# A change to a kernel

A Trainium2 kernel in raw Bass. Each change is traced through the code before it is run; then its result is given, and at the end why.

## The inputs

The reference program's inputs, by name, type and shape:

~~~text
x: float32 [8, 256, 256]
ctx_1024: float32 [8, 256, 256]
mask_SxS_bc0: bool [256, 256]
mask_BxSxS2_if1: int32 [8, 256, 256]
L0_xattn_Wq: float32 [256, 256]
L0_xattn_bq: float32 [256]
L0_xattn_Wk: float32 [256, 256]
L0_xattn_bk: float32 [256]
L0_xattn_Wv: float32 [256, 256]
L0_xattn_bv: float32 [256]
L0_xattn_gamma: float32 [256]
L0_xattn_beta: float32 [256]
L0_ffn_gate_w: float32 [8, 256]
L0_ffn_experts_gate_up: float32 [8, 704, 256]
L0_ffn_experts_down: float32 [8, 256, 352]
L0_ffn_shared_gate_w: float32 [704, 256]
L0_ffn_shared_up_w: float32 [704, 256]
L0_ffn_shared_down_w: float32 [256, 704]
L0_ffn_shared_expert_gate_w: float32 [1, 256]
L1_xattn_Wq: float32 [256, 256]
L1_xattn_Wk: float32 [256, 256]
L1_xattn_Wv: float32 [256, 256]
L1_xattn_hist_W: float32 [256, 512]
L1_xattn_hist_b: float32 [512]
L1_xattn_hist_ln_g: float32 [512]
L1_xattn_hist_ln_b: float32 [512]
L1_xattn_ctx_W1: float32 [512, 128]
L1_xattn_ctx_b1: float32 [128]
L1_xattn_ctx_W2: float32 [128, 1]
L1_xattn_ctx_b2: float32 [1]
L1_xattn_kg_W1: float32 [512, 256]
L1_xattn_kg_b1: float32 [256]
L1_xattn_kg_ln_g: float32 [256]
L1_xattn_kg_ln_b: float32 [256]
L1_xattn_kg_W2: float32 [256, 144]
L1_xattn_kg_b2: float32 [144]
L1_xattn_proj_W: float32 [256, 256]
L1_xattn_proj_b: float32 [256]
L1_ffn_Wg: float32 [256, 8]
L1_ffn_bg: float32 [8]
L1_ffn_W1: float32 [8, 256, 1024]
L1_ffn_b1: float32 [8, 1024]
L1_ffn_W2: float32 [8, 1024, 256]
L1_ffn_b2: float32 [8, 256]
L2_xattn_Wq: float32 [256, 256]
L2_xattn_bq: float32 [256]
L2_xattn_Wk: float32 [256, 256]
L2_xattn_bk: float32 [256]
L2_xattn_Wv: float32 [256, 256]
L2_xattn_bv: float32 [256]
L2_ffn_router_w0: float32 [256, 32]
L2_ffn_wg0: float32 [32, 256, 128]
L2_ffn_wu0: float32 [32, 256, 128]
L2_ffn_wd0: float32 [32, 128, 256]
L2_ffn_router_w1: float32 [256, 32]
L2_ffn_wg1: float32 [32, 256, 128]
L2_ffn_wu1: float32 [32, 256, 128]
L2_ffn_wd1: float32 [32, 128, 256]
L3_xattn_Wq: float32 [256, 256]
L3_xattn_bq: float32 [256]
L3_xattn_Wk: float32 [256, 256]
L3_xattn_bk: float32 [256]
L3_xattn_Wv: float32 [256, 256]
L3_xattn_bv: float32 [256]
L3_xattn_Wo: float32 [256, 256]
L3_xattn_bo: float32 [256]
L3_ffn_w_router: float32 [256, 32]
L3_ffn_w_gate: float32 [32, 256, 256]
L3_ffn_w_up: float32 [32, 256, 256]
L3_ffn_w_down: float32 [32, 256, 256]
~~~

## The kernel

This version passes the check below. Parts that the changes do not touch are left out, as marked.

~~~python
from contextlib import ExitStack
import concourse.bass as bass
from concourse import mybir
F32 = mybir.dt.float32
BF16 = mybir.dt.bfloat16
I32 = mybir.dt.int32
U32 = mybir.dt.uint32
U8 = mybir.dt.uint8
ALU = mybir.AluOpType
ACT = mybir.ActivationFunctionType
X = mybir.AxisListType.X
P = 128
B, SEQ, D = 8, 256, 256
TILES = B * SEQ // P
DC = D // P
# ... lines 16 to 20 left out
LN_EPS = 1e-5
TAPS = 3
MOST_TILES = 64
class Steps:
    def __init__(self, engine, semaphore):
        self.engine, self.semaphore, self.n = engine, semaphore, 0
# ... lines 27 to 30 left out
class Core:
    def __init__(self, nc, whole):
        self.nc, self.whole = nc, whole
    def keep(self, name, shape, dtype=F32):
        return self.whole.enter_context(self.nc.sbuf_tensor(name, shape, dtype))
class Stage:
    def __init__(self, core, name):
        self.core, self.name, self.nc = core, name, core.nc
        self.stack = ExitStack()
        self.sems = []
    def __enter__(self):
        return self
    def __exit__(self, *error):
        self.stack.__exit__(*error)
        if error[0] is None:
            self.nc.clear_and_free_semaphores(self.sems)
            self.nc.all_engine_barrier()
    def sb(self, name, shape, dtype=F32):
        return self.stack.enter_context(self.nc.sbuf_tensor(f"{self.name}_{name}", shape, dtype))
    def psum(self, name, shape, dtype=F32):
        return self.stack.enter_context(self.nc.psum_tensor(f"{self.name}_{name}", shape, dtype))
    def sem(self, name):
        self.sems.append(self.nc.alloc_semaphore(f"{self.name}_{name}"))
        return self.sems[-1]
    def block(self):
        return self.stack.enter_context(self.nc.Block())
def dyn(index, size=P):
    return bass.ds(index * size, size)
def row_statistics(v, steps, src, st, mean, rstd, work, stats_done, var_ready, std_ready):
    with v.Fori(0, TILES // 8) as i:
        for p in range(8):
            v.bn_stats(st[:, 8 * i + p, :], src[:, 8 * i + p, :]).then_inc(stats_done, 1)
# ... lines 63 to 72 left out
    v.wait_ge(std_ready, 1)
    steps.done(v.reciprocal(rstd[:, :], work[:, 4, :]))
def norm_stage(core, name, x, xn, xnT, ident, router=None, logits=None):
    nc = core.nc
    with Stage(core, name) as s:
        st = s.sb("st", [P, TILES, 6])
        mean = s.sb("mean", [P, TILES])
        rstd = s.sb("rstd", [P, TILES])
        work = s.sb("work", [P, 5, TILES])
        row = s.sb("row", [P, 4, D])
        ps_t = s.psum("ps_t", [P, 2, 512])
        stats_done, var_ready, std_ready = s.sem("stats_done"), s.sem("var_ready"), s.sem("std_ready")
        own = s.sem("own")
        row_ready, row_copied = s.sem("row_ready"), [s.sem(f"row_copied{p}") for p in range(4)]
        turned, tile_free = s.sem("turned"), s.sem("tile_free")
        if router is not None:
            E = router.shape[1] // DC
            w = s.sb("router", [P, DC, E])
            colT = s.sb("colT", [P, 4, DC, P])
            ps_l = s.psum("ps_l", [P, TILES, E])
            w_loaded, col_ready, logits_ready = s.sem("w_loaded"), s.sem("col_ready"), s.sem("logits_ready")
        block = s.block()
        @block.sync
        def _(sp):
            if router is not None:
                sp.dma_start(w[:, :, :], router.rearrange("p (c e) -> p c e", c=DC)).then_inc(w_loaded, 16)
        @block.vector
        def _(v):
            steps = Steps(v, own)
            row_statistics(v, steps, x, st, mean, rstd, work, stats_done, var_ready, std_ready)
            with v.Fori(0, TILES // 4) as i:
                for p in range(4):
                    t = 4 * i + p
                    v.wait_ge(turned, t + 1)
                    v.wait_ge(row_copied[p], i + 1)
                    v.tensor_scalar(row[:, p, :], x[:, t, :], mean[:, bass.ds(t, 1)], rstd[:, bass.ds(t, 1)],
                                    ALU.subtract, ALU.mult).then_inc(row_ready, 1)
            if router is not None:
                v.wait_ge(logits_ready, TILES + 4)
                v.tensor_copy(logits[:, :, 0:E], ps_l[:, :, :])
        @block.gpsimd
        def _(pool):
            for copied in row_copied:
                pool.sem_inc(copied, 1)
            with pool.Fori(0, TILES // 4) as i:
                for p in (0, 2):
                    t = 4 * i + p
                    pool.wait_ge(row_ready, t + 1)
                    pool.tensor_copy(xn[:, t, :], row[:, p, :]).then_inc(row_copied[p], 1)
        @block.scalar
        def _(act):
            act.sem_inc(tile_free, 2)
            act.wait_ge(var_ready, 1)
            act.activation(work[:, 4, :], work[:, 3, :], ACT.Sqrt).then_inc(std_ready, 1)
            with act.Fori(0, TILES // 4) as i:
                for p in range(4):
                    t = 4 * i + p
                    if p % 2:
                        act.wait_ge(row_ready, t + 1)
                        act.copy(xn[:, t, :], row[:, p, :]).then_inc(row_copied[p], 1)
                    act.wait_ge(turned, t + 5)
                    tile_T = ps_t[:, p % 2, 0:D].rearrange("p (c n) -> p c n", c=DC)
                    if router is not None:
                        act.wait_ge(logits_ready, t + 1)
                        act.copy(colT[:, p, :, :], tile_T).then_inc(col_ready, 1)
                    act.copy(xnT[:, :, dyn(t)], tile_T).then_inc(tile_free, 1)
        @block.tensor
        def _(pe):
            pe.sem_inc(turned, 4)
            if router is not None:
                pe.sem_inc(logits_ready, 4)
                pe.wait_ge(w_loaded, 16)
            def turn(i, p):
                t = 4 * i + p
                pe.wait_ge(row_ready, t + 1)
                pe.wait_ge(tile_free, t + 1)
                for c in range(DC):
                    last = pe.transpose(ps_t[:, p % 2, c * P:(c + 1) * P], row[:, p, c * P:(c + 1) * P], ident[:, :])
                last.then_inc(turned, 1)
            def route(i, p):
                t = 4 * i + p
                pe.wait_ge(col_ready, t + 1)
                for c in range(DC):
                    last = pe.matmul(ps_l[:, t, :], colT[:, p, c, :], w[:, c, :],
                                     start=(c == 0), stop=(c == DC - 1), skip_group_check=True)
                last.then_inc(logits_ready, 1)
            with pe.Fori(0, TILES // 4) as i:
                for step in range(5):
                    if step < 4:
# ... lines 162 to 167 stand in the diff
    with Stage(core, name) as s:
        w = s.sb("w", [P, W3 + 2 * DC + D])
        wq, wk, wv = (w[:, n * DC * D:(n + 1) * DC * D].rearrange("p (c n) -> p c n", c=DC) for n in range(3))
        bq, bk, bv = w[:, W3:W3 + DC], w[:, W3 + DC:W3 + 2 * DC], w[0:1, W3 + 2 * DC:]
        ctx = s.sb("ctx", [P, 2, DC, SEQ])
        qT, kT, vv = s.sb("qT", [P, DC, SEQ]), s.sb("kT", [P, DC, SEQ]), s.sb("v", [P, QC, D])
        probs, probsT = s.sb("probs", [P, QC, SEQ]), s.sb("probsT", [P, QC, SEQ])
        warm = s.sb("warm", [P, 1])
        negmax, total, inv = s.sb("negmax", [P, QC]), s.sb("total", [P, QC]), s.sb("inv", [P, QC])
        ps_q, ps_k, ps_v, ps_s, ps_pT, ps_o = (s.psum(n, [P, 2, D]) for n in
# ... lines 178 to 181 left out
        turned, probsT_ready, mixed, added, own = (s.sem(n) for n in
                                                   ("turned", "probsT_ready", "mixed", "added", "own"))
        block = s.block()
        @block.sync
        def _(sp):
            sp.dma_start(w[:, :], w_dram).then_inc(w_loaded, 16)
            with sp.Fori(0, B // 2) as i:
                for p in range(2):
                    b = 2 * i + p
                    sp.wait_ge(projected, 3 * b + 3)
                    sp.dma_start(ctx[:, p, :, :].rearrange("p c n -> p (c n)"), ctxT[dyn(b), :])\
                        .then_inc(ctx_loaded[p], 16)
        @block.tensor
        def _(pe):
            pe.sem_inc(projected, 6)
            pe.wait_ge(w_loaded, 16)
            with pe.Fori(0, B // 2) as i:
                for p in range(2):
                    b = 2 * i + p
                    for oc in range(DC):
                        for c in range(DC):
                            last = pe.matmul(ps_q[:, oc, :], wq[:, c, oc * P:(oc + 1) * P],
                                             xnT[:, c, dyn(b, SEQ)], start=(c == 0), stop=(c == DC - 1))
# ... lines 205 to 229 left out
                    last.then_inc(turned, 1)
                    pe.wait_ge(probsT_ready, b + 1)
                    pe.wait_ge(v_ready, b + 1)
                    pe.wait_ge(added, b + 1)
# ... lines 234 to 239 left out
        def _(act):
            act.activation(warm[:, :], ones[:, 0:1], ACT.Exp)
            with act.Fori(0, B) as b:
# ... lines 243 to 247 left out
                act.wait_ge(added, b + 1)
                act.copy(vv[:, :, :], ps_v[:, :, :]).then_inc(v_ready, 1)
# ... lines 250 to 255 left out
        def _(v):
            steps = Steps(v, own)
            v.sem_inc(added, 1)
            with v.Fori(0, B) as b:
# ... lines 260 to 265 left out
                v.wait_ge(turned, b + 1)
# ... lines 267 to 273 left out
                last.then_inc(added, 1)
def post_norm_stage(core, name, x, r, gain_bias):
    with Stage(core, name) as s:
        st, mean, rstd = s.sb("st", [P, TILES, 6]), s.sb("mean", [P, TILES]), s.sb("rstd", [P, TILES])
        work = s.sb("work", [P, 5, TILES])
        row = s.sb("row", [P, 4, D])
        gb = s.sb("gb", [P, 2, D])
        stats_done, var_ready, std_ready = s.sem("stats_done"), s.sem("var_ready"), s.sem("std_ready")
        own, gb_loaded, normed = s.sem("own"), s.sem("gb_loaded"), s.sem("normed")
        scaled, row_free = s.sem("scaled"), s.sem("row_free")
        block = s.block()
        @block.sync
        def _(sp):
            sp.dma_start(gb[:, :, :], gain_bias.rearrange("(o a) n -> o a n", o=1).to_broadcast([P, 2, D]))\
                .then_inc(gb_loaded, 16)
        @block.scalar
        def _(act):
            act.wait_ge(var_ready, 1)
            act.activation(work[:, 4, :], work[:, 3, :], ACT.Sqrt).then_inc(std_ready, 1)
        @block.gpsimd
        def _(pool):
            pool.sem_inc(row_free, 4)
            pool.wait_ge(gb_loaded, 16)
            with pool.Fori(0, TILES // 4) as i:
                for p in range(4):
                    t = 4 * i + p
                    pool.wait_ge(scaled, t + 1)
                    pool.tensor_tensor(row[:, p, :], row[:, p, :], gb[:, 1, :], ALU.add).then_inc(normed, 1)
                    pool.wait_ge(normed, t + 1)
                    pool.tensor_tensor(x[:, t, :], x[:, t, :], row[:, p, :], ALU.add).then_inc(row_free, 1)
            pool.wait_ge(row_free, TILES + 4)
        @block.vector
        def _(v):
# ... lines 307 to 310 left out
            with v.Fori(0, TILES // 4) as i:
                for p in range(4):
# ... lines 313 to 317 left out
                    v.tensor_tensor(row[:, p, :], row[:, p, :], gb[:, 0, :], ALU.mult).then_inc(scaled, 1)
class Tables:
    def __init__(self, core, most_tiles):
        self.row_iota = core.keep("row_iota", [P, P])
        self.column = core.keep("column", [P, 1])
        self.before = core.keep("before", [P, P])
        self.token_id = {1: core.keep("token_id1", [P, TILES]), 2: core.keep("token_id2", [P, TILES * 2])}
        self.zeros = core.keep("zeros", [P, 64])
        self.token_of = core.keep("token_of", [P, most_tiles], U32)
        self.weights_of = core.keep("weights_of", [P, most_tiles], U32)
        self.slot_of = core.keep("slot_of", [P, TILES * 2], U32)
        self.coef = core.keep("coef", [P, TILES * 2])
def route_stage(core, name, lg, E, K, NT, tb, ones, xn, xn_dram, bias=None, capacity=None, factor=1.0):
    NK = TILES * K
    with Stage(core, name) as s:
# ... lines 333 to 356 left out
            bias_sb = s.sb("bias", [P, E])
        block = s.block()
        @block.sync
        def _(sp):
            if bias is not None:
                sp.dma_start(bias_sb[:, :], bias.to_broadcast([P, E])).then_inc(bias_loaded, 16)
            if xn_dram is not None:
                sp.dma_start(xn_dram.rearrange("(t p) d -> p t d", p=P), xn[:, :, :]).then_inc(xn_stored, 16)
                sp.wait_ge(xn_stored, 16)
        @block.scalar
        def _(act):
            act.wait_ge(shifted, 2)
            act.activation(ex[:, :, :], ex[:, :, :], ACT.Exp).then_inc(exped, 1)
            act.activation(ek[:, :, :], ek[:, :, :], ACT.Exp).then_inc(exped, 1)
        @block.tensor
        def _(pe):
# ... lines 373 to 379 left out
            with pe.Fori(0, NK // 4) as i:
                for p in range(4):
                    pe.wait_ge(perm_ready, 4 * i + p + 1)
                    pe.matmul(out, lane_hot[:, p, :], tile_hot[:, p, :], start=False, stop=False,
                              skip_group_check=True).then_inc(perm_used, 1)
            pe.matmul(out, ones[:, :], tb.zeros[:, 0:NT], start=False, stop=True,
                      skip_group_check=True).then_inc(perm_used, 1)
        @block.vector
        def _(v):
# ... lines 389 to 417 left out
            coef = tb.coef[:, 0:NK].rearrange("p (t k) -> p t k", k=K)
# ... lines 419 to 482 left out
def experts_stage(core, name, NT, rows, chunks, w_dram, tb, xn_dram, y_dram, ident, ones, biased=False, ahead=8):
    F = sum(chunks)
# ... lines 485 to 487 left out
    with Stage(core, name) as s:
# ... lines 489 to 491 left out
        warm = s.sb("warm", [P, 1])
# ... lines 493 to 501 left out
        stored = [s.sem(f"stored{p}") for p in range(2)]
        ix_ready, ix_passed, w_passed = s.sem("ix_ready"), s.sem("ix_passed"), s.sem("w_passed")
        turned, xT_ready = s.sem("turned"), s.sem("xT_ready")
        gu_ready, silu_ready, h_ready = s.sem("gu_ready"), s.sem("silu_ready"), s.sem("h_ready")
        y_ready, y_copied = s.sem("y_ready"), s.sem("y_copied")
        block = s.block()
# ... lines 508 to 514 left out
        def _(pool):
            with pool.Fori(0, NT // ahead) as i:
                for u in range(ahead):
                    j = ahead * i + u
                    pool.wait_ge(y_ready, j + 1)
                    pool.tensor_copy(x_ix[:, u, :], tb.token_of[:, bass.ds(j, 1)]).then_inc(ix_ready, 1)
                    pool.wait_ge(ix_ready, j + 1)
                    pool.sem_inc(ix_passed, 1)
                    pool.indirect_dma_start(xg[:, u, :], None, xn_dram,
                                            bass.IndirectOffsetOnAxis(ap=x_ix[:, u, :], axis=0))\
                        .then_inc(x_in[u], 16)
        @block.tensor
        def _(pe):
            pe.sem_inc(y_ready, ahead)
            def turn_rows(i, u):
# ... lines 530 to 532 left out
                last.then_inc(turned, 1)
# ... lines 534 to 567 left out
        def _(act):
# ... lines 569 to 571 left out
            def copy_rows(i, u):
                act.wait_ge(turned, ahead * i + u + 1)
                act.copy(xT[:, u % 2, :, :], ps_x[:, u % 2, 0:D].rearrange("p (c n) -> p c n", c=DC))\
                    .then_inc(xT_ready, 1)
            def nonlinear(i, u):
                p, j = u % 2, ahead * i + u
                act.wait_ge(gu_ready, j + 1)
                if biased:
                    act.wait_ge(y_ready, j + ahead - 1)
                    for c in range(NF):
                        last = act.activation(h[:, p, c, :], ps_g[:, p, c * P:c * P + rows], ACT.Silu,
                                              bias=b1(u, c))
# ... lines 584 to 596 left out
        def _(v):
# ... lines 598 to 607 left out
            def copy_out(i, u):
                v.wait_ge(y_ready, ahead * i + u + 1 + ahead)
                v.wait_ge(stored[u % 2], 16 * (ahead // 2 * i + u // 2 + 1))
                v.tensor_copy(y[0:rows, u % 2, :], ps_y[0:rows, u % 2, 0:D]).then_inc(y_copied, 1)
# ... lines 612 to 618 left out
        def _(sp):
            for p in range(2):
                sp.sem_inc(stored[p], 16)
            def load_weights(i, u):
# ... lines 623 to 625 left out
                row = sp.value_load(tb.weights_of[0:1, bass.ds(j, 1)], min_val=0, max_val=w_dram.shape[0] - P)
                sp.dma_start(w[:, u, :], w_dram[bass.ds(row, P), :]).then_inc(w_in[u], 16)
            def store(i, u):
                j = ahead * i + u
                sp.wait_ge(y_copied, j + 3)
                sp.dma_start(y_dram[dyn(j, rows), :], y[0:rows, u % 2, :]).then_inc(stored[u % 2], 16)
            for u in range(ahead):
                load_weights(0, u)
            with sp.Fori(1, NT // ahead) as i:
                for u in range(ahead):
                    load_weights(i, u)
                    store(i - 1, u)
            for u in range(ahead):
                store(NT // ahead - 1, u)
            for p in range(2):
                sp.wait_ge(stored[p], 16 * (NT // 2 + 1))
def combine_stage(core, name, K, tb, y_dram, x, xn=None):
    with Stage(core, name) as s:
        yg = s.sb("yg", [P, 4, K, D])
        ix = s.sb("ix", [P, 4, K], U32)
        y_in = [[s.sem(f"y_in{p}{k}") for k in range(K)] for p in range(4)]
        ix_ready, ix_passed, used, own = s.sem("ix_ready"), s.sem("ix_passed"), s.sem("used"), s.sem("own")
        block = s.block()
        @block.gpsimd
        def _(pool):
            with pool.Fori(0, TILES // 4) as i:
                for p in range(4):
                    t = 4 * i + p
                    pool.wait_ge(used, t + 1)
                    pool.tensor_copy(ix[:, p, :], tb.slot_of[:, dyn(t, K)]).then_inc(ix_ready, 1)
                    pool.wait_ge(ix_ready, t + 1)
                    pool.sem_inc(ix_passed, 1)
                    for k in range(K):
                        pool.indirect_dma_start(yg[:, p, k, :], None, y_dram,
                                                bass.IndirectOffsetOnAxis(ap=ix[:, p, k:k + 1], axis=0))\
                            .then_inc(y_in[p][k], 16)
        @block.vector
        def _(v):
            v.sem_inc(used, 4)
            if xn is not None:
                v.tensor_tensor(x[:, :, :], x[:, :, :], xn[:, :, :], ALU.add).then_inc(own, 1)
                v.wait_ge(own, 1)
            first = 1 if xn is not None else 0
            with v.Fori(0, TILES // 4) as i:
                for p in range(4):
                    t = 4 * i + p
                    for k in range(K):
                        v.wait_ge(y_in[p][k], 16 * (i + 1))
                        if k == K - 1:
                            if K == 2:
                                v.wait_ge(own, first + t + 1)
                            v.scalar_tensor_tensor(x[:, t, :], yg[:, p, k, :], tb.coef[:, bass.ds(t * K + k, 1)],
                                                   x[:, t, :], ALU.mult, ALU.add).then_inc(used, 1)
# ... lines 679 to 684 stand in the diff
    NF = len(chunks)
    BANKS = NF // 2
    def bank_parts(n):
        return ((P, 2 * n, 2 * n + 2),) if chunks[2 * n + 1] == P else ((P, 2 * n, 2 * n + 1),
                                                                       (chunks[-1], 2 * n + 1, 2 * n + 2))
    with Stage(core, name) as s:
        w = s.sb("w", [P, w_dram.shape[1]])
        gate_w = w[:, 0:DC * F].rearrange("p (c f) -> p c f", c=DC)
# ... lines 693 to 695 left out
        share, warm = s.sb("share", [P, TILES]), s.sb("warm", [P, 1])
        ps_g, ps_u, ps_y = (s.psum(n, [P, m, 256]) for n, m in (("ps_g", NF), ("ps_u", NF), ("ps_y", 2)))
        w_loaded, share_ready, gu_ready, silu_ready = (s.sem(n) for n in
                                                       ("w_loaded", "share_ready", "gu_ready", "silu_ready"))
        h_ready, y_ready, added = s.sem("h_ready"), s.sem("y_ready"), s.sem("added")
        block = s.block()
        @block.sync
        def _(sp):
            sp.dma_start(w[:, :], w_dram).then_inc(w_loaded, 16)
        @block.tensor
        def _(pe):
            pe.wait_ge(w_loaded, 16)
            with pe.Fori(0, B) as b:
                for j, m in enumerate(chunks):
                    for ps, wt in ((ps_g, gate_w), (ps_u, up_w)):
                        for c in range(DC):
                            last = pe.matmul(ps[0:m, j, :], wt[:, c, j * P:j * P + m], xnT[:, c, dyn(b, SEQ)],
# ... lines 713 to 716 left out
                pe.wait_ge(added, b + 1)
# ... lines 718 to 723 left out
        def _(act):
            act.wait_ge(w_loaded, 16)
            act.activation(share[:, :], gate_logit, ACT.Sigmoid).then_inc(share_ready, 1)
            act.activation(warm[:, :], w[:, 0:1], ACT.Silu)
            with act.Fori(0, B) as b:
                for n in range(BANKS):
                    act.wait_ge(gu_ready, b * BANKS + n + 1)
                    for m, j0, j1 in bank_parts(n):
                        last = act.activation(silu[0:m, j0:j1, :], ps_g[0:m, j0:j1, :], ACT.Silu)
                    last.then_inc(silu_ready, 1)
        @block.vector
        def _(v):
            v.sem_inc(added, 1)
            v.wait_ge(share_ready, 1)
            with v.Fori(0, B) as b:
# ... lines 739 to 749 left out
                last.then_inc(added, 1)
def project_stage(core, name, x, mixed, w_dram, ident, ones):
    with Stage(core, name) as s:
        w = s.sb("w", [P, DC * D + D])
        row, rowT = s.sb("row", [P, 4, D]), s.sb("rowT", [P, 2, DC, P])
        ps_t, ps_y = s.psum("ps_t", [P, 2, 512]), s.psum("ps_y", [P, 2, 512])
        w_loaded, row_ready, turned, rowT_ready, summed, added = (
            s.sem(n) for n in ("w_loaded", "row_ready", "turned", "rowT_ready", "summed", "added"))
        block = s.block()
        @block.sync
        def _(sp):
            sp.dma_start(w[:, :], w_dram).then_inc(w_loaded, 16)
        @block.gpsimd
        def _(pool):
            with pool.Fori(0, TILES // 4) as i:
                for p in range(4):
                    pool.wait_ge(turned, 4 * i + p + 1)
                    pool.tensor_copy(row[:, p, :], mixed[:, 4 * i + p, :]).then_inc(row_ready, 1)
        @block.scalar
        def _(act):
            with act.Fori(0, TILES // 4) as i:
                for p in range(4):
                    act.wait_ge(turned, 4 * i + p + 5)
                    act.wait_ge(added, 4 * i + p + 1)
                    act.copy(rowT[:, p % 2, :, :], ps_t[:, p % 2, 0:D].rearrange("p (c n) -> p c n", c=DC))\
                        .then_inc(rowT_ready, 1)
        @block.tensor
        def _(pe):
            pe.sem_inc(turned, 4)
            pe.sem_inc(rowT_ready, 2)
            pe.wait_ge(w_loaded, 16)
            def turn(i, p):
                pe.wait_ge(row_ready, 4 * i + p + 1)
                pe.wait_ge(rowT_ready, 4 * i + p + 1)
                for c in range(DC):
                    last = pe.transpose(ps_t[:, p % 2, c * P:(c + 1) * P], row[:, p, c * P:(c + 1) * P], ident[:, :])
                last.then_inc(turned, 1)
# ... lines 787 to 799 left out
        def _(v):
            v.sem_inc(added, 2)
            with v.Fori(0, TILES // 2) as i:
                for p in range(2):
                    t = 2 * i + p
                    v.wait_ge(summed, t + 1)
                    v.tensor_tensor(x[:, t, :], x[:, t, :], ps_y[:, p, 0:D], ALU.add).then_inc(added, 1)
def context_kernels_stage(core, name, ctxT, a, ident, ones, tb, kernels):
    C, A1, T9 = 2 * D, P, HEADS * TAPS * TAPS
    CC = C // P
    with Stage(core, name) as s:
# ... lines 811 to 818 left out
        st = s.sb("st", [P, TILES, 6])
        mean, rstd, work = s.sb("mean", [P, TILES]), s.sb("rstd", [P, TILES]), s.sb("work", [P, 5, TILES])
        row = s.sb("row", [P, 4, C])
# ... lines 822 to 835 left out
        hidden, copied, measured = s.sem("hidden"), s.sem("copied"), s.sem("measured")
        var_ready, std_ready, own, pool_own = (s.sem(n) for n in ("var_ready", "std_ready", "own", "pool_own"))
        normed, scaled, gelued, turned = (s.sem(n) for n in ("normed", "scaled", "gelued", "turned"))
# ... lines 839 to 841 left out
        warm = s.sb("warm", [P, 1])
        def tiles(engine, parts):
            with engine.Fori(0, TILES // 4) as i:
                for step in range(4 + len(parts) - 1):
                    for lag, part in enumerate(parts):
                        if part and 0 <= step - lag < 4:
                            part(4 * i + step - lag, 2 * i + (step - lag) // 2, step - lag)
        block = s.block()
# ... lines 850 to 854 left out
        def _(sp):
            for to, of in ((hist, a["hist"]), (w1, a["ctx_net"]), (kg1, a["kg1"]), (kg2, a["kg2"])):
                sp.dma_start(to[:, :], of).then_inc(loaded, 16)
            for to, of, n in ((gb, a["hist_gb"], C), (kg_gb, a["kg_gb"], D)):
                sp.dma_start(to[:, :, :], of.rearrange("(o a) n -> o a n", o=1).to_broadcast([P, 2, n]))\
                    .then_inc(loaded, 16)
            with sp.Fori(0, B // 2) as i:
                for p in range(2):
                    sp.wait_ge(hidden, 2 * (2 * i + p) + 2)
                    sp.dma_start(ctx[:, p, :, :].rearrange("p c n -> p (c n)"), ctxT[dyn(2 * i + p), :])\
                        .then_inc(ctx_in[p], 16)
        @block.tensor
        def _(pe):
            pe.sem_inc(hidden, 4)
            pe.sem_inc(turned, 4)
# ... lines 870 to 872 left out
            with pe.Fori(0, B // 2) as i:
                for p in range(2):
                    pe.wait_ge(ctx_in[p], 16 * (i + 1))
                    for q in range(QC):
                        t = 2 * (2 * i + p) + q
                        pe.wait_ge(copied, t + 1)
                        pe.wait_ge(measured, t + 1)
# ... lines 880 to 884 left out
            def turn(t, b, u):
                pe.wait_ge(gelued, t + 1)
                pe.wait_ge(rowT_ready, t + 1)
                for c in range(CC):
                    last = pe.transpose(ps_b[:, u % 2, c * P:(c + 1) * P], row[:, u, c * P:(c + 1) * P], ident[:, :])
                last.then_inc(turned, 1)
# ... lines 891 to 930 left out
            for b in range(B):
                bank = (ps_a[:, 1], ps_b[:, 1], ps_c[:, 1])[b // 3]
                last = pe.matmul(bank[:, (b % 3) * T9:(b % 3 + 1) * T9], pick[:, b, :],
                                 taps[:, :, :].rearrange("b h t -> b (h t)"), start=True, stop=True,
                                 skip_group_check=True)
            last.then_inc(relay, 1)
        @block.gpsimd
        def _(pool):
            pool.memset(w_cols[:, :, :], 0.0)
            pool.memset(pick[:, :, :], 1.0).then_inc(pool_own, 1)
            pool.wait_ge(pool_own, 1)
            pool.affine_select(out=pick[:, :, :], in_=pick[:, :, :], compare_op=ALU.is_equal, fill=0.0, base=0,
                               pattern=[[-1, B], [0, P]], channel_multiplier=1).then_inc(pool_own, 1)
            pool.wait_ge(loaded, 96)
            def add_bias(t, b, u):
                pool.wait_ge(scaled, t + 1)
                pool.tensor_tensor(row[:, u, :], row[:, u, :], gb[:, 1, :], ALU.add).then_inc(normed, 1)
            tiles(pool, (add_bias,))
        @block.scalar
        def _(act):
# ... lines 951 to 954 left out
            with act.Fori(0, TILES // 2) as i:
                for p in range(2):
                    t = 2 * i + p
                    act.wait_ge(hidden, t + 5)
                    act.wait_ge(measured, t + 3)
                    act.copy(z[:, t, :], ps_a[:, p, :]).then_inc(copied, 1)
            act.wait_ge(var_ready, 1)
            act.activation(work[:, 4, :], work[:, 3, :], ACT.Sqrt).then_inc(std_ready, 1)
            act.activation(warm[:, :], ones[:, 0:1], ACT.Gelu)
            def nonlinear(t, b, u):
                act.wait_ge(normed, t + 1)
                act.activation(row[:, u, :], row[:, u, :], ACT.Gelu).then_inc(gelued, 1)
                act.wait_ge(gelued, t + 1)
                act.copy(z[:, t, :], row[:, u, :]).then_inc(z_kept, 1)
            def first_layer(t, b, u):
                act.wait_ge(a1_summed, t + 3)
                act.wait_ge(weighed, t + 1)
                act.activation(a1[:, u % 2, :], ps_c[:, u % 2, 0:P], ACT.Gelu, bias=b1).then_inc(a1_ready, 1)
# ... lines 973 to 976 left out
            act.activation(k_work[:, 5:6], k_work[:, 4:5], ACT.Sqrt).then_inc(relay, 1)
# ... lines 978 to 982 left out
        def _(v):
            steps = Steps(v, own)
            v.sem_inc(measured, 2)
# ... lines 986 to 988 left out
            with v.Fori(0, TILES // 2) as i:
                for p in range(2):
                    t = 2 * i + p
                    v.wait_ge(hidden, t + 5)
                    v.bn_stats(st[:, t, :], ps_a[:, p, :]).then_inc(measured, 1)
            v.wait_ge(measured, TILES + 2)
# ... lines 995 to 1003 left out
            v.wait_ge(std_ready, 1)
# ... lines 1005 to 1007 left out
            def normalise(t, b, u):
                v.wait_ge(turned, t + 1)
# ... lines 1010 to 1013 left out
                v.tensor_tensor(row[:, u, :], row[:, u, :], gb[:, 0, :], ALU.mult).then_inc(scaled, 1)
# ... lines 1015 to 1077 left out
PIECES = 3
PRODUCTS = ((0, 0), (1, 0), (2, 0), (0, 1), (1, 1), (0, 2))
STACK = len(PRODUCTS) * HD
# ... lines 1081 to 1084 left out
def split_heads_stage(core, name, mode, xnT, ctxT, w_dram, dst, ident, ident16, ones, piece_rows,
# ... lines 1086 to 1090 left out
    with Stage(core, name) as s:
# ... lines 1092 to 1105 left out
        warm = s.sb("warm", [P, 1])
# ... lines 1107 to 1117 left out
        pieces_ready, scored, maxed, max_split, max_turned, rows_ready = (
# ... lines 1119 to 1126 left out
        block = s.block()
# ... lines 1128 to 1208 left out
        def _(pool):
            pool.memset(vv[:, :, :, :, HD + 1:VW], 0.0)
            pool.memset(vv[:, :, :, :, HD:HD + 1], 1.0)
            pool.memset(max_pieces[:, PIECES * HALF * QC:], 0.0).then_inc(constants, 1)
            for u in range(SPLIT_BY_DVE, ROUNDS):
                split(pool, u)
        @block.tensor
        def _(pe):
# ... lines 1217 to 1241 left out
            def score(u, h):
# ... lines 1243 to 1250 left out
                if masking:
                    pe.matmul(out, ident16[:, :], mask_add[:, 0, b % 2, :], start=True, stop=False,
                              skip_group_check=True)
# ... lines 1254 to 1262 left out
            def scoreT(u, h):
# ... lines 1264 to 1271 left out
                rows = STACK + PIECES
                if masking:
                    pe.matmul(out, ident16[:, :], mask_add[:, 1, b % 2, :], start=True, stop=False,
                              skip_group_check=True)
# ... lines 1276 to 1450 left out
def conv_heads_stage(core, name, xnT, w_dram, dst, ident, ident16, ones, mask, kernels, piece_rows):
# ... lines 1452 to 1456 left out
    with Stage(core, name) as s:
# ... lines 1458 to 1474 left out
        warm = s.sb("warm", [P, 1])
        ps_s, ps_c, ps_t = (s.psum(n, [P, 2, 512]) for n in ("ps_s", "ps_c", "ps_t"))
# ... lines 1477 to 1485 left out
        maxed, exped, turned, probsT_ready, mixed, taken, own = (
            s.sem(n) for n in ("maxed", "exped", "turned", "probsT_ready", "mixed", "taken", "own"))
        stacked = [s.sem(f"stacked{r}") for r in range(SLOTS)]
        block = s.block()
        def heads(i, r, lags):
            for h in range(HALF):
                for lag, step in lags:
                    H = HALF * r + h - lag
# ... lines 1494 to 1497 left out
        def _(sp):
            sp.dma_start(w[:, :], w_dram).then_inc(w_loaded, 16)
            sp.dma_start(ctx[:, :, :], xnT[:, :, 0:SEQ]).then_inc(ctx_loaded, 16)
# ... lines 1501 to 1525 left out
            def context(b):
                sp.wait_ge(v_projected, 2 * b)
                passed()
                sp.dma_start(ctx[:, :, :], xnT[:, :, dyn(b, SEQ)]).then_inc(ctx_loaded, 16)
# ... lines 1530 to 1548 left out
        def _(pe):
# ... lines 1550 to 1597 left out
            def turn(i, H):
                h, n = H % HALF, ALL * i + H
                pe.wait_ge(exped, n + 3)
                pe.wait_ge(probsT_ready, n + 1)
                for kc in range(QC):
                    for qc in range(QC):
                        last = pe.transpose(ps_t[:, h % 2, kc * SEQ + qc * P:kc * SEQ + (qc + 1) * P],
                                            probs[:, h % 2, qc, kc * P:(kc + 1) * P], ident[:, :])
                last.then_inc(turned, 1)
# ... lines 1607 to 1641 left out
        def _(act):
# ... lines 1643 to 1646 left out
            def place_values(i, r):
# ... lines 1648 to 1651 left out
                act.copy(vv[:, r, :, :], ps_p[:, 0:QC * P].rearrange("p (t n) -> p t n", t=QC)).then_inc(v_placed, 1)
            def exponential(i, H):
                r, h, n = H // HALF, H % HALF, ALL * i + H
                act.wait_ge(maxed, n + 1)
                act.wait_ge(turned, n + 1)
                for qc in range(QC):
                    last = act.activation(probs[:, h % 2, qc, :], ps_c[:, h % 2, qc * SEQ:(qc + 1) * SEQ], ACT.Exp,
                                          bias=negmax[:, h % 2, qc:qc + 1], accum_out=total[:, r % 2, h, qc:qc + 1])
                last.then_inc(exped, 1)
            def copy_turned(i, H):
                h, n = H % HALF, ALL * i + H
                act.wait_ge(turned, n + 3)
# ... lines 1664 to 1704 left out
        def _(v):
# ... lines 1706 to 1765 left out
            def finish(i, r):
                u, p, b = SLOTS * i + r, r % 2, 2 * i + r // 2
                v.wait_ge(mixed, HALF * (u + 1) + 2)
                steps.done(v.reciprocal(inv[:, :, :], total[:, p, :, :]))
# ... lines 1770 to 1788 left out
            steps.n = first + per_loop * (LOOPS - 2)
            loop(LOOPS - 1, 1)
            row_max(LOOPS - 1, ALL - 1)
            finish(LOOPS - 1, SLOTS - 1)
def build(nc, ins, outs, stages=99):
    i = ins
    with ExitStack() as whole:
        core = Core(nc, whole)
        x = core.keep("x", [P, TILES, D])
# ... lines 1798 to 1803 stand in the diff
        tb = Tables(core, MOST_TILES)
        xn_dram = nc.dram_tensor("xn_rows", (TILES * P, D), F32).ap()
        y_dram = nc.dram_tensor("y_rows", (MOST_TILES * P, D), F32).ap()
        piece_rows = nc.dram_tensor("piece_rows", (2, 2, PIECES, HD, HALF, SEQ), BF16).ap()
        x_rows = i["x"].rearrange("(t p) d -> p t d", p=P)
        with Stage(core, "load") as s:
            x_loaded, zeroed = s.sem("x_loaded"), s.sem("zeroed")
            block = s.block()
            @block.sync
            def _(sp):
                sp.dma_start(x[:, :, :], x_rows).then_inc(x_loaded, 16)
                sp.wait_ge(x_loaded, 16)
# ... lines 1816 to 1821 stand in the diff
                pool.iota(tb.column[:, :], [[0, 1]], base=0, channel_multiplier=1,
                          allow_small_or_imprecise_dtypes=True)
                for k in (1, 2):
                    pool.iota(tb.token_id[k][:, :].rearrange("p (t k) -> p t k", k=k), [[P, TILES], [0, k]],
                              base=0, channel_multiplier=1, allow_small_or_imprecise_dtypes=True)
                pool.memset(tb.before[:, :], 1.0).then_inc(zeroed, 1)
                pool.memset(ident16[:, :], 0.0)
                pool.memset(ident[:, :], 0.0).then_inc(zeroed, 1)
                pool.wait_ge(zeroed, 2)
                pool.affine_select(out=tb.before[:, :], in_=tb.before[:, :], compare_op=ALU.is_gt, fill=0.0,
                                   base=0, pattern=[[1, P]], channel_multiplier=-1)
                for eye in (ident, ident16):
                    pool.affine_select(out=eye[:, :], in_=eye[:, :], compare_op=ALU.not_equal, fill=1.0,
                                       base=0, pattern=[[-1, P]], channel_multiplier=1)
        norm_stage(core, "norm0", x, xn, xnT, ident)
        single_head_stage(core, "attn0", xn, xnT, i["ctxT"], i["w0"], ident, ones)
        post_norm_stage(core, "post0", x, xn, i["gb0"])
        norm_stage(core, "norm0f", x, xn, xnT, ident, i["router0"], logits)
        NT = TILES * 2 + 8
        route_stage(core, "route0", logits[:, :, 0:8], 8, 2, NT, tb, ones, xn, xn_dram)
        experts_stage(core, "experts0", NT, P, [128, 128, 96], i["experts0"], tb, xn_dram, y_dram, ident, ones)
        shared_stage(core, "shared0", xnT, logits[:, :, 8], i["shared0"], x)
        combine_stage(core, "combine0", 2, tb, y_dram[0:NT * P, :], x)
        kernels = core.keep("kernels", [P, B * HEADS * TAPS * TAPS])
        context_kernels_stage(core, "kernels1", i["ctxT"], i, ident, ones, tb, kernels)
        norm_stage(core, "norm1", x, xn, xnT, ident)
        conv_heads_stage(core, "heads1", xnT, i["heads1"], xn, ident, ident16, ones, i["mask1"],
                         kernels, piece_rows)
        project_stage(core, "proj1", x, xn, i["proj1"], ident, ones)
        norm_stage(core, "norm1f", x, xn, xnT, ident, i["router1"], logits)
        NT = TILES + 8
# ... lines 1853 to 1860 stand in the diff
        NT = TILES * 2 + 32
        for n in range(2):
# ... lines 1863 to 1884 stand in the diff
def _in_partition_0(row):
    import numpy as np
    out = np.zeros((P, row.size), row.dtype)
    out[0] = row.reshape(-1)
    return out
def _layouts(a):
    import numpy as np
    cat = lambda *parts: np.ascontiguousarray(np.concatenate(parts, axis=1))
# ... lines 1893 to 1899 left out
    def expert_rows(gate, up, down):
        E, _, F = gate.shape
        NF = -(-F // P)
        parts = [m.reshape(E, DC, P, F).transpose(0, 2, 1, 3).reshape(E, P, DC * F)
                 for m in (gate, up) if m is not None]
        full = np.zeros((E, NF * P, D), down.dtype)
        full[:, :F] = down
        parts.append(full.reshape(E, NF, P, D).transpose(0, 2, 1, 3).reshape(E, P, NF * D))
        return np.concatenate(parts, axis=2).reshape(E * P, -1)
    swap = lambda m: np.swapaxes(m, -1, -2)
    I = g("L0_ffn_experts_down").shape[2]
# ... lines 1911 to 1919 left out
    o["experts1"] = np.concatenate([w1, b1, b2], axis=2).reshape(8 * P, -1)
# ... lines 1921 to 1963 left out
~~~

## The check

Each version is built for the chip and then run in the instruction-level simulator with its race detector on. The run must end, and the outputs must be finite and agree with the reference within bounds. A version can fail by a data race, a semaphore race, a deadlock, NaN or inf, wrong values, a read of memory that it has not written, or a refusal by the build. The simulator fills memory that was never written with NaN and refuses most reads of bytes that still belong to an earlier tile.

## Change 1, to the kernel above

~~~diff
--- before.py
+++ after.py
@@ -162,6 +162,60 @@
                         turn(i, step)
                     if step >= 1 and router is not None:
                         route(i, step - 1)
+class RowNorm:
+    def __init__(self, s, name, src, xn, xnT, ident, eps, group, ps_t, router=None, ps_l=None):
+        self.src, self.xn, self.xnT, self.ident, self.eps = src, xn, xnT, ident, eps
+        self.group, self.ps_t, self.router, self.ps_l = group, ps_t, router, ps_l
+        self.st, self.mv = s.sb(f"{name}_st", [P, TILES, 6]), s.sb(f"{name}_mv", [P, TILES, 2])
+        self.std, self.rstd, self.shift = (s.sb(f"{name}_{n}", [P, TILES]) for n in ("std", "rstd", "shift"))
+        self.measured, self.aggregated, self.std_ready, self.inverted, self.scaled = (
+            s.sem(f"{name}_{n}") for n in ("measured", "aggregated", "std_ready", "inverted", "scaled"))
+        self.rows_ready, self.turned, self.columns_ready, self.routed = (
+            s.sem(f"{name}_{n}") for n in ("rows_ready", "turned", "columns_ready", "routed"))
+    def tiles(self, g):
+        return slice(self.group * g, self.group * (g + 1))
+    def statistics(self, v, t):
+        v.bn_stats(self.st[:, t, :], self.src[:, t, :]).then_inc(self.measured, 1)
+    def aggregate(self, v, g):
+        v.wait_ge(self.measured, self.group * (g + 1))
+        for t in range(self.group * g, self.group * (g + 1)):
+            last = v.bn_aggr(self.mv[:, t, :], self.st[:, t, :])
+        last.then_inc(self.aggregated, 1)
+    def deviation(self, act, g):
+        act.wait_ge(self.aggregated, g + 1)
+        act.activation(self.std[:, self.tiles(g)], self.mv[:, self.tiles(g), 1], ACT.Sqrt, bias=self.eps)\
+            .then_inc(self.std_ready, 1)
+    def scales(self, v, g):
+        v.wait_ge(self.std_ready, g + 1)
+        v.reciprocal(self.rstd[:, self.tiles(g)], self.std[:, self.tiles(g)]).then_inc(self.inverted, 1)
+        v.wait_ge(self.inverted, g + 1)
+        v.scalar_tensor_tensor(self.shift[:, self.tiles(g)], self.mv[:, self.tiles(g), 0], -1.0,
+                               self.rstd[:, self.tiles(g)], ALU.mult, ALU.mult).then_inc(self.scaled, 1)
+    def row(self, act, t):
+        act.wait_ge(self.scaled, t // self.group + 1)
+        act.activation(self.xn[:, t, :], self.src[:, t, :], ACT.Identity, bias=self.shift[:, t:t + 1],
+                       scale=self.rstd[:, t:t + 1]).then_inc(self.rows_ready, 1)
+    def turn(self, pe, k, bank):
+        pe.wait_ge(self.rows_ready, 2 * k + 2)
+        for c in range(DC):
+            for t in (2 * k, 2 * k + 1):
+                last = pe.transpose(self.ps_t[:, bank, c * SEQ + (t % 2) * P:c * SEQ + (t % 2 + 1) * P],
+                                    self.xn[:, t, c * P:(c + 1) * P], self.ident[:, :])
+        last.then_inc(self.turned, 1)
+    def columns(self, act, k, bank):
+        act.wait_ge(self.turned, k + 1)
+        act.copy(self.xnT[:, :, k * SEQ:(k + 1) * SEQ],
+                 self.ps_t[:, bank, :].rearrange("p (c n) -> p c n", c=DC)).then_inc(self.columns_ready, 1)
+    def route(self, pe, t):
+        pe.wait_ge(self.columns_ready, t // 2 + 1)
+        for c in range(DC):
+            last = pe.matmul(self.ps_l[:, t, :], self.xnT[:, c, t * P:(t + 1) * P], self.router[:, c, :],
+                             start=(c == 0), stop=(c == DC - 1), skip_group_check=True)
+        last.then_inc(self.routed, 1)
+    def keep_logits(self, v, logits):
+        E = self.router.shape[2]
+        v.wait_ge(self.routed, TILES)
+        v.tensor_copy(logits[:, :, 0:E], self.ps_l[:, :, :])
 def single_head_stage(core, name, xn, xnT, ctxT, w_dram, ident, ones):
     nc = core.nc
     W3 = 3 * DC * D
@@ -679,6 +733,87 @@
                         else:
                             v.scalar_tensor_tensor(x[:, t, :], yg[:, p, k, :], tb.coef[:, bass.ds(t * K + k, 1)],
                                                    x[:, t, :], ALU.mult, ALU.add).then_inc(own, 1)
+def combine_norm_stage(core, name, K, tb, y_dram, x, xn, xnT, ident, eps):
+    GT, DEEP = 4, 8
+    with Stage(core, name) as s:
+        yg = s.sb("yg", [P, DEEP, K, D])
+        warm = s.sb("warm", [P, 1])
+        ps_n = s.psum("ps_n", [P, 2, 512])
+        norm = RowNorm(s, "norm", x, xn, xnT, ident, eps, GT, ps_n)
+        y_in = [[s.sem(f"y_in{p}{k}") for k in range(K)] for p in range(DEEP)]
+        first_added, added = s.sem("first_added"), s.sem("added")
+        block = s.block()
+        @block.gpsimd
+        def _(pool):
+            for t in range(TILES):
+                if t >= DEEP:
+                    pool.wait_ge(added, t - DEEP + 1)
+                for k in range(K):
+                    pool.indirect_dma_start(yg[:, t % DEEP, k, :], None, y_dram,
+                                            bass.IndirectOffsetOnAxis(ap=tb.slot_of[:, t * K + k:t * K + k + 1], axis=0))\
+                        .then_inc(y_in[t % DEEP][k], 16)
+        @block.vector
+        def _(v):
+            for t in range(TILES + 2):
+                if t < TILES:
+                    for k in range(K):
+                        v.wait_ge(y_in[t % DEEP][k], 16 * (t // DEEP + 1))
+                        if k > 0:
+                            v.wait_ge(first_added, t + 1)
+                        v.scalar_tensor_tensor(x[:, t, :], yg[:, t % DEEP, k, :], tb.coef[:, t * K + k:t * K + k + 1],
+                                               x[:, t, :], ALU.mult, ALU.add)\
+                            .then_inc(added if k == K - 1 else first_added, 1)
+                    v.wait_ge(added, t + 1)
+                    norm.statistics(v, t)
+                    if t % GT == GT - 1:
+                        norm.aggregate(v, t // GT)
+                if t >= GT and t % GT == 1:
+                    norm.scales(v, (t - GT) // GT)
+        @block.scalar
+        def _(act):
+            act.activation(warm[:, :], eps, ACT.Sqrt)
+            for g in range(TILES // GT):
+                norm.deviation(act, g)
+                for t in range(GT * g, GT * (g + 1)):
+                    norm.row(act, t)
+                for k in (2 * g, 2 * g + 1):
+                    norm.columns(act, k, k % 2)
+        @block.tensor
+        def _(pe):
+            for k in range(TILES // 2):
+                if k >= 2:
+                    pe.wait_ge(norm.columns_ready, k - 1)
+                norm.turn(pe, k, k % 2)
+def combine_store_stage(core, name, tb, y_dram, x, xn, out):
+    GT = 4
+    with Stage(core, name) as s:
+        yg = s.sb("yg", [P, TILES, D])
+        y_in = [s.sem(f"y_in{t}") for t in range(TILES)]
+        added, stored, residual = s.sem("added"), s.sem("stored"), s.sem("residual")
+        block = s.block()
+        @block.gpsimd
+        def _(pool):
+            for t in range(TILES):
+                pool.indirect_dma_start(yg[:, t, :], None, y_dram,
+                                        bass.IndirectOffsetOnAxis(ap=tb.slot_of[:, t:t + 1], axis=0))\
+                    .then_inc(y_in[t], 16)
+        @block.vector
+        def _(v):
+            for g in range(TILES // GT):
+                v.tensor_tensor(x[:, GT * g:GT * (g + 1), :], x[:, GT * g:GT * (g + 1), :],
+                                xn[:, GT * g:GT * (g + 1), :], ALU.add).then_inc(residual, 1)
+                v.wait_ge(residual, g + 1)
+                for t in range(GT * g, GT * (g + 1)):
+                    v.wait_ge(y_in[t], 16)
+                    v.scalar_tensor_tensor(x[:, t, :], yg[:, t, :], tb.coef[:, t:t + 1], x[:, t, :],
+                                           ALU.mult, ALU.add).then_inc(added, 1)
+        @block.sync
+        def _(sp):
+            rows = out.rearrange("(t p) d -> p t d", p=P)
+            for g in range(TILES // GT):
+                sp.wait_ge(added, GT * (g + 1))
+                sp.dma_start(rows[:, GT * g:GT * (g + 1), :], x[:, GT * g:GT * (g + 1), :]).then_inc(stored, 16)
+            sp.wait_ge(stored, 16 * (TILES // GT))
 def shared_stage(core, name, xnT, gate_logit, w_dram, x):
     F = 704
     chunks = [P] * (F // P) + [F % P]
@@ -1798,6 +1933,7 @@
         xn = core.keep("xn", [P, TILES, D])
         xnT = core.keep("xnT", [P, DC, TILES * P])
         ident = core.keep("ident", [P, P])
+        eps = core.keep("eps", [P, 1])
         ones = core.keep("ones", [P, P])
         ident16 = core.keep("ident16", [P, P], BF16)
         logits = core.keep("logits", [P, TILES, 64])
@@ -1816,6 +1952,7 @@
             @block.gpsimd
             def _(pool):
                 pool.memset(ones[:, :], 1.0)
+                pool.memset(eps[:, :], LN_EPS)
                 pool.memset(tb.zeros[:, :], 0.0)
                 pool.iota(tb.row_iota[:, :], [[1, P]], base=0, channel_multiplier=0,
                           allow_small_or_imprecise_dtypes=True)
@@ -1853,8 +1990,7 @@
         route_stage(core, "route1", logits[:, :, 0:8], 8, 1, NT, tb, ones, xn, xn_dram, bias=i["router_bias1"])
         experts_stage(core, "experts1", NT, P, [P] * 8, i["experts1"], tb, xn_dram, y_dram, ident, ones,
                       biased=True, ahead=4)
-        combine_stage(core, "combine1", 1, tb, y_dram[0:NT * P, :], x)
-        norm_stage(core, "norm2", x, xn, xnT, ident)
+        combine_norm_stage(core, "combine1", 1, tb, y_dram[0:NT * P, :], x, xn, xnT, ident, eps[:, 0:1])
         split_heads_stage(core, "heads2", MASKED, xnT, i["ctxT"], i["heads2"], x, ident, ident16, ones,
                           piece_rows, mask=i["mask2"])
         norm_stage(core, "norm2f", x, xn, xnT, ident, i["router2"], logits)
@@ -1863,22 +1999,16 @@
             route_stage(core, f"route2_{n}", logits[:, :, 32 * n:32 * n + 32], 32, 2, NT, tb, ones, xn,
                         None if n else xn_dram, factor=0.5)
             experts_stage(core, f"experts2_{n}", NT, P, [P], i[f"experts2_{n}"], tb, xn_dram, y_dram, ident, ones)
-            combine_stage(core, f"combine2_{n}", 2, tb, y_dram[0:NT * P, :], x)
-        norm_stage(core, "norm3", x, xn, xnT, ident)
+            if n == 0:
+                combine_stage(core, f"combine2_{n}", 2, tb, y_dram[0:NT * P, :], x)
+        combine_norm_stage(core, "combine2_1", 2, tb, y_dram[0:NT * P, :], x, xn, xnT, ident, eps[:, 0:1])
         split_heads_stage(core, "heads3", PLAIN, xnT, i["ctxT"], i["heads3"], xn, ident, ident16, ones, piece_rows)
         project_stage(core, "proj3", x, xn, i["proj3"], ident, ones)
         norm_stage(core, "norm3f", x, xn, xnT, ident, i["router3"], logits)
         CAP = -(-5 * TILES * P // (4 * 32))
         route_stage(core, "route3", logits[:, :, 0:32], 32, 1, 32, tb, ones, xn, xn_dram, capacity=CAP)
         experts_stage(core, "experts3", 32, CAP, [P, P], i["experts3"], tb, xn_dram, y_dram, ident, ones)
-        combine_stage(core, "combine3", 1, tb, y_dram[0:32 * CAP, :], x, xn)
-        with Stage(core, "store") as s:
-            stored = s.sem("stored")
-            block = s.block()
-            @block.sync
-            def _(sp):
-                sp.dma_start(outs.rearrange("(t p) d -> p t d", p=P), x[:, :, :]).then_inc(stored, 16)
-                sp.wait_ge(stored, 16)
+        combine_store_stage(core, "combine3", tb, y_dram[0:32 * CAP, :], x, xn, outs)
 def _columns(w):
     K, n = w.shape
     return w.reshape(K // P, P, n).transpose(1, 0, 2).reshape(P, -1)
~~~

### Trace

1. The hunks, in order.
   - `RowNorm`: buffers `st`, `mv`, `std`, `rstd`, `shift`; nine semaphores; one borrowed PSUM pair `ps_t`.
   - `combine_norm_stage`: `yg` with 8 slots, `ps_n` [P,2,512], semaphores `y_in`, `first_added`, `added`; writes `x`, `xn`, `xnT`.
   - `combine_store_stage`: `yg` with 16 slots, 16 `y_in`, `added`, `stored`, `residual`; writes `x` and `out`.
   - `build`: keeps `eps` [P,1], memset in "load".
   - `build` calls: combine1 plus norm2, combine2_1 plus norm3, and combine3 plus store become merged stages.

2. Constants: `TILES` = 8·256/128 = 16, `DC` = 2, `GT` = 4, `DEEP` = 8. There are 4 groups and 8 transposed pairs k.

3. Gather into `yg`. Are slots reused too early? Tile 0 to 7 need no wait. At t = 8 the pool runs `pool.wait_ge(added, t - DEEP + 1)`, so `added` ≥ 1, meaning tile 0's last accumulate is complete. For K = 2 that accumulate waited `first_added` ≥ 1, so the k = 0 read of slot 0 is complete too. At t = 15 the wait is 8, tile 7. The slot waits are correct.

4. Can a `y_in` wait be met by a mixture of DMAs? Each (slot, k) has its own semaphore. The second DMA on it, for t + 8, is issued only after the vector engine passed the first wait of 16; the second wait is 16·(8//8+1) = 32. One DMA is in flight per semaphore, the discipline that the Trainium skill's DMA page ("DMA: Bandwidth & Descriptors") asks for.

5. Offsets. The old stage copied a dynamic column to `ix`; the new one gives `tb.slot_of[:, t*K+k:t*K+k+1]`, a static [P,1] U32 column. The old read was `dyn(t, K)`, elements t·K to t·K+K−1, so the index agrees. Who writes it? The routing stage, closed by the stage-end barrier; no instruction in the new stage writes it. The range stays within 16·2 = 32 columns.

6. Vector accumulation. For t = 0, k = 0 reads and writes `x[:, 0, :]`; with K = 2, `v.wait_ge(first_added, 1)` orders k = 1 after it. Then `v.wait_ge(added, 1)` orders `bn_stats`. The Vector page of the Trainium skill ("VectorE: DVE Perf Modes") warns that same-engine read-after-write needs a semaphore; here each has one. With K = 1, k = 0 increments `added` directly.

7. Aggregation. At t = 3: `measured` ≥ 4, four `bn_aggr` into `mv[:, 0:4, :]`, the last increments `aggregated` to 1. At t = 15: `measured` ≥ 16, `aggregated` 4. `st[:, t, :]` is six values, `mv[:, t, :]` two, mean first and variance second, the order that `deviation` (index 1) and `scales` (index 0) use. The last increment stands for the three earlier ones because the vector queue is strict FIFO, and each output is a disjoint slice.

8. Are all groups scaled? The condition `t >= GT and t % GT == 1` holds at t = 5, 9, 13, 17, giving g = 0, 1, 2, 3; `range(TILES + 2)` reaches 17. Only the `t < TILES` part is skipped at 16 and 17. No group is lost.

9. Data through the square root. ACT waits `aggregated` ≥ g+1, reads `mv[:, tiles, 1]` with step 2, bias `eps`, and increments `std_ready`. Vector waits that, inverts, waits `inverted` ≥ g+1, and forms shift = mean·(−1)·rstd. The identity then yields rstd·x − mean·rstd, the normalised row. While ACT reads group g of `mv` or `rstd`, vector writes group g+1: different bytes.

10. Could the four engines lock? At t = 5 vector holds for `std_ready` 1, whose `aggregated` 1 was raised at t = 3. ACT then needs `scaled` 1, given at t = 5. At t = 9 vector needs `std_ready` 2; ACT must first finish rows 0 to 3 and columns 0 and 1, which need PE only. PE turn(0) needs `rows_ready` 2, turn(1) needs 4. ACT then meets `aggregated` 2 from t = 7. At t = 17 it needs `std_ready` 4, with PE done through k = 5; turn(5) waits `columns_ready` 4 and `rows_ready` 12, both earlier. No cycle.

11. PSUM. `ps_n[:, bank, :]` is 512 fp32, one 2 KiB bank each. Does PE write a bank while ACT reads it? turn(2) waits `columns_ready` ≥ 1, set after columns(0) read bank 0; turn(7) waits 6, columns(5) out of bank 1. columns(k) waits `turned` ≥ k+1, on the last of four transposes. The PSUM page of the Trainium skill ("PSUM — Partial Sum Buffer") makes collisions a matter of bank and quadrant; two banks and these waits keep them apart.

12. Layout: column c·256 + (t%2)·128 in the bank, rearranged to [P, 2, 256] and copied to `xnT[:, :, 256k:256k+256]`. For t = 5, k = 2, tokens land at 512+128 = 640 = 5·128. This matches `dyn(t)` of the old stage.

13. `eps`: written by the memset in "load" before that stage's barrier; read as `warm` input and bias afterwards. Every other new buffer is fully written before use: 16 tiles of `st` and `mv`, 4 groups of `std`, `rstd`, `shift`.

14. `combine_store_stage`. Group g: residual add over four tiles, `v.wait_ge(residual, g + 1)`, then per tile `y_in[t]` ≥ 16 and accumulate. The store waits `added` ≥ 4, 8, 12, 16. Does a store read a tile being written? Group 0's store covers tiles 0 to 3, later vector writes cover 4 up. Four stores share `stored`, but the sole wait is 64, the full sum. `yg` has one slot per tile, so no reuse.

15. Removed blocks: the old store's wait is replaced by the 64 wait; old norm2 and norm3 outputs `xn` and `xnT` are both produced anew. Combine2_0 keeps its old stage, and `NT` is unchanged for 2_1. The stage semaphores, 27 at K = 2, are freed at exit. At K = 2 `yg` takes 16 KiB against 8 KiB before, in stages that hold little else; kept memory grows by one [P,1].

16. Rounding of the fused shift form differs slightly from subtract-then-multiply; for finite means of this kind it is a last-bit effect, though later routing could amplify it. Operands: a per-partition scale and bias on ACT are legal, and the pool touches no PSUM.

17. Forecast: a pass. The riskiest new access is ACT's read of `x`, `rstd` and `shift` while vector moves to later tiles; `act.wait_ge(self.scaled, t // self.group + 1)` closes it. The residue is numeric drift and builder limits that the printed lines do not show.

Verdict before the run: it passes the check (chance of passing: 84 in 100).

### Result

The version passed the check. It also gave the right result on a Trainium2 chip.

## Why change 1 passed

A near version failed with a data race:

~~~text
RaceCondition: Single-core race (core 0)
WRITE(combine1_norm_rstd) without proper synchronization with prior op READ(combine1_norm_rstd) which is DVE instruction #2120, but this WRITE is only synchronized with DVE instructions through #2119.
[cut]
~~~

From that version to this one:

~~~diff
--- before.py
+++ after.py
@@ -755,5 +755,5 @@
         @block.vector
         def _(v):
-            for t in range(TILES + 3):
+            for t in range(TILES + 2):
                 if t < TILES:
                     for k in range(K):
@@ -768,6 +768,6 @@
                     if t % GT == GT - 1:
                         norm.aggregate(v, t // GT)
-                if t >= GT and t % GT == 1 or t == TILES + 2:
-                    norm.scales(v, min((t - GT) // GT, TILES // GT - 1))
+                if t >= GT and t % GT == 1:
+                    norm.scales(v, (t - GT) // GT)
         @block.scalar
         def _(act):
~~~

The easiest place to break is the call of `norm.scales`, which lags the statistics and runs past the tile loop. With `TILES` = 16 and `GT` = 4, `t >= GT and t % GT == 1` holds at t = 5, 9, 13 and 17, so `(t - GT) // GT` is 0, 1, 2, 3. Each group's `rstd` slice is therefore written once by `v.reciprocal`, and nothing has to wait for its readers before a rewrite.

The near version ran to t = 18 through `range(TILES + 3)` and `or t == TILES + 2`. There `min((t - GT) // GT, TILES // GT - 1)` gives 3 again. The second `reciprocal` rewrites group 3 of `rstd`. Before it, `v.wait_ge(self.std_ready, g + 1)` asks for 4, already reached, and the last wait on vector work was `inverted` ≥ 4. The vector engine never waits on `scaled`, which the reading `scalar_tensor_tensor` increments; only ACT does, in `row`. Likely #2119 is the first `reciprocal` and #2120 that reader: the write is synchronized through the former only.

The deciding rule comes from the message: a vector write needs a completed wait or an explicit drain that covers an earlier vector read of the same bytes, even though both are on one engine. The Vector page measures read-after-write only, so it does not settle this pair on a chip; the near version on a chip is not run.

The trace in hindsight. The forecast was right. Step 8 decided it: it ran the loop to 17 and found groups 0, 1, 2, 3, one call each, which is what the near version lost. Step 9 adds that vector's next group touches different bytes. Neither asked what a second write of a group would meet, since no such write exists in this version.



Step 17's builder limits and numeric drift, and step 16's amplification through later routing, were open doubts; the pass and the right result on the chip settle them for this version. Step 15's "hold little else" and step 16's "last-bit effect" were estimates rather than counts.

To carry over. When a pipelined loop calls a lagged step after its last tile, list the group index of every call: a group handled twice rewrites a buffer such as `rstd`, and the wait on its first writer does not cover its reader.
